# A change to a kernel

A Trainium2 kernel in raw Bass. Each change is traced through the code before it is run; then its result is given, and at the end why.

## The inputs

The reference program's inputs, by name, type and shape:

~~~text
L0_attn_x: float32 [2, 1024, 256]
L0_attn_Wq: float32 [256, 256]
L0_attn_Wk: float32 [256, 256]
L0_attn_Wv: float32 [256, 256]
L0_attn_Wp: float32 [256, 256]
L0_attn_bp: float32 [256]
L0_ffn_W_fc: float32 [1024, 256]
L0_ffn_W_proj: float32 [256, 1024]
L1_attn_wq_a: float32 [192, 256]
L1_attn_q_a_ln_w: float32 [192]
L1_attn_wq_b: float32 [3072, 192]
L1_attn_wkv_a: float32 [128, 256]
L1_attn_kv_a_ln_w: float32 [64]
L1_attn_wkv_b: float32 [4096, 64]
L1_attn_wo: float32 [256, 2048]
L1_ffn_w1: float32 [704, 256]
L1_ffn_w2: float32 [704, 256]
L1_ffn_w3: float32 [256, 704]
~~~

## The kernel

This version passes the check below. Parts that the changes do not touch are left out, as marked.

~~~python
import concourse.bass as bass
from concourse import mybir
from contextlib import ExitStack
F32 = mybir.dt.float32
F32R = mybir.dt.float32r
BF16 = mybir.dt.bfloat16
ALU = mybir.AluOpType
ACT = mybir.ActivationFunctionType
AX = mybir.AxisListType
P = 128
B, T, E = 2, 1024, 256
NT = T // P
# ... lines 13 to 22 left out
TOK_B = TOK_G // 2
# ... lines 24 to 39 left out
LAG = 4
# ... lines 41 to 48 left out
    def sem(self, name):
        s = self.ctx.enter_context(self.nc.semaphore(f"{self.tag}_{name}"))
        self.sems.append(s)
        return s
# ... lines 53 to 95 left out
    seen = []
# ... lines 97 to 113 left out
def dve_low(e, banks, units, high, low):
    for u, (srcs, hi, lo) in enumerate(units):
# ... lines 116 to 119 left out
        e.tensor_tensor(lo, banks[u % len(banks)][0:m, 0:n], hi[0:m].bitcast(F32), ALU.subtract).then_inc(low, 1)
# ... lines 121 to 159 left out
def weights0(nc, C, W, Wq, Wk, Wv, Wp, Wfc, Wproj):
    with Phase(nc, "w0") as ph:
# ... lines 162 to 202 left out
        with nc.Block() as block:
# ... lines 204 to 218 left out
            def _(e):
                link = chained(e, step)
                def ternary(src, dst, came, made):
# ... lines 222 to 230 left out
                    link(e.tensor_tensor(pos[:, :, :], pos[:, :, :], neg[:, :, :], ALU.subtract))
# ... lines 232 to 241 left out
def layer_norm_engines(ph, C, x, came, xn, xt_h, xt_l, banks):
# ... lines 243 to 246 left out
    S = {n: ph.sem(n) for n in ("ln_step", "var_ready", "std_ready", "xn_ready", "turned", "high", "low")}
# ... lines 248 to 251 left out
    def dve(e, link):
        for tt in range(NT):
# ... lines 254 to 256 left out
        for tt in range(NT):
# ... lines 258 to 263 left out
        for tt in range(NT):
            e.tensor_scalar(xn[:, tt, :], x[:, tt, :], mv[:, tt, 0:1], rstd[:, tt:tt + 1],
                            ALU.subtract, ALU.mult).then_inc(S["xn_ready"], 1)
# ... lines 267 to 274 left out
def project0(ph, C, W, b, x_in, xt_h, xt_l, x, qk_d, v_d, bias, bp):
# ... lines 276 to 339 left out
    def project_vector(e, n):
        kind, mt, c = jobs[n]
        if kind == "qk":
            e.wait_ge(high, n + 1)
            at = slice(c * HALF, (c + 1) * HALF)
            e.scalar_tensor_tensor(out=stage_l[:, mt, at], in0=banks[n % 2][:, :], scalar=factor(mt),
                                   in1=stage_h[:, mt, at].bitcast(F32), op0=ALU.mult,
                                   op1=ALU.subtract).then_inc(low, 1)
# ... lines 348 to 353 left out
def feed0(ph, C, W, before, b, xt_h, xt_l, x, bias, acc_d):
# ... lines 355 to 363 left out
        ph.sem(n) for n in ("up", "relu", "squared", "high", "low", "fourth", "joined"))
    down, sums, root, step, biased, added, out = (
        ph.sem(n) for n in ("down", "sums", "root", "step", "biased", "added", "out"))
# ... lines 367 to 431 left out
    def vector(e):
        for tt in range(NT):
            e.tensor_tensor(x[:, tt, :], x[:, tt, :], bias[:, :], ALU.add).then_inc(biased, 1)
        def join(n):
            c, m = jobs[n]
            e.wait_ge(high, n + 1)
            e.tensor_tensor(h_l[:, c, m, :], h[:, n % RING, :], h_h[:, c, m, :].bitcast(F32),
                            ALU.subtract).then_inc(low, 1)
# ... lines 440 to 457 left out
        for tt in range(NT):
# ... lines 459 to 462 left out
        acc = acc_d[b].rearrange("(t p) m -> p t m", p=P)
        for n in range(NT // 2):
            t = slice(2 * n, 2 * n + 2)
            e.wait_ge(added, 2 * n + 2)
            e.dma_start(acc[:, t, :], x[:, t, :]).then_inc(out, 16)
        e.wait_ge(out, 16 * (NT // 2))
    return Programs(tensor=tensor, scalar=scalar, gpsimd=gpsimd, vector=vector, sync=sync)
class Core:
    def __init__(self, heads, groups):
        self.heads, self.groups = heads, groups
        self.steps = [(c, hd, 2 * c + i) for c in range(NQC) for hd in range(heads) for i in range(2)]
        self.SG = len(self.steps)
        self.SI = 2 * self.SG
        self.per_chunk = 2 * heads
        self.pieces = self.per_chunk - 1
        self.out_lag = LAG + 2 + self.pieces
        self.units = [self.n_units(i) for _, _, i in self.steps]
        self.UG = sum(self.units)
    def wide(self, t):
        return sum(self.steps[x % self.SG][2] >= 4 for x in range(t))
    @staticmethod
    def n_units(i):
        return (i + 4) // 4
    def unit0(self, t):
        return t // self.SG * self.UG + sum(self.units[:t % self.SG])
    def iterate(self, e, slot, tail):
        n_it = self.groups // 2
        for t in range(self.SI):
            slot(0, t, False, False)
        for n in range(1, n_it - 1):
            for t in range(self.SI):
                slot(n, t, True, False)
        for t in range(self.SI + tail):
            slot(n_it - 1, t, True, True)
def wait_place(e, core, n, t, later, ot_out):
    tt = t - core.out_lag
    if later and 0 <= tt < core.SI and (tt + 1) % core.per_chunk == 0 and core.steps[tt % core.SG][0] == 0:
        e.wait_ge(ot_out[tt // core.SG], n * 16)
class Soft:
    def __init__(self, ph, core):
        self.core = core
        self.p = ph.sb("p", [P, NPB, T])
        self.pt = ph.sb("pt", [P, 2, core.heads, NT, QC])
        self.nm = ph.sb("nm", [P, NST])
        self.part = ph.sb("part", [P, NST])
        self.halved = ph.sem("halved")
        self.l = ph.sb("l", [P, NST])
        self.rl = ph.sb("rl", [P, NST])
        self.scored = ph.sem("scored")
        self.maxed = ph.sem("maxed")
        self.exped = ph.sem("exped")
        self.recip = ph.sem("recip")
        self.gate = ph.sem("gate")
        self.normed = ph.sem("normed")
        self.turned = ph.sem("turned")
        self.ev_dve = ph.sem("ev_dve")
        self.ev_act = ph.sem("ev_act")
        self.pv = ph.sem("pv")
        self.o_out = ph.sem("o_out")
def softmax_dve(e, C, s, n, t, later):
    core = s.core
    S = n * core.SI + t
    evacuate(e, C, s, n, t, later, 0)
    if t < core.SI:
        c, hd, i = core.steps[t % core.SG]
        e.wait_ge(s.scored, S + 1)
        k = t % NST
        k0, k1 = i // 4 * HALF, (i + 1) * P
        so_far = -MASKED
        if k0:
            so_far = s.part[:, k:k + 1]
            e.tensor_reduce(so_far, C.score[t % 2][:, 0:k0], AX.X, ALU.min).then_inc(s.halved, 1)
            e.wait_ge(s.halved, n * core.wide(core.SI) + core.wide(t + 1))
        tail = C.score[t % 2][:, k0:k1]
        e.tensor_tensor_reduce(out=tail, in0=tail, in1=C.mask_a[:, HALF - (k1 - k0):HALF], scale=1.0,
                               scalar=so_far, op0=ALU.add, op1=ALU.min,
                               accum_out=s.nm[:, k:k + 1]).then_inc(s.maxed, 1)
    if (t >= 1 or later) and t - 1 < core.SI:
        k = (t - 1) % NST
        e.wait_ge(s.exped, S)
# ... lines 543 to 549 stand in the diff
    u0 = core.unit0(tt % core.SI) + (0 if tt >= 0 else -2 * core.UG)
    mine = s.ev_act if parity else s.ev_dve
    cc = tt // core.SG * NQC + c
    for w in range(core.n_units(i)):
        if (u0 + w) % 2 != parity:
            continue
        U = n * 2 * core.UG + u0 + w
        e.wait_ge(s.turned, U + 1)
        if later or cc >= 2:
            e.wait_ge(s.pv, n * 2 * NQC + cc - 1)
        k0, k1 = 4 * w, min(4 * w + 4, i + 1)
        dst = s.pt[:, c % 2, hd, k0:k1, (i % 2) * P:(i % 2 + 1) * P]
        src = C.turn[parity][:, 0:(k1 - k0) * P].rearrange("p (k q) -> p k q", q=P)
        if parity:
            e.activation(dst, src, ACT.Copy).then_inc(mine, 1)
        else:
            e.tensor_copy(dst, src).then_inc(mine, 1)
def softmax_act(e, C, s, n, t, later):
    core = s.core
    S = n * core.SI + t
    evacuate(e, C, s, n, t, later, 1)
    if t < core.SI:
        c, hd, i = core.steps[t % core.SG]
        k = t % NST
        e.wait_ge(s.maxed, S + 1)
        if later or t >= NPB:
            e.wait_ge(s.turned, turned_after(core, n, t - NPB))
        e.activation(s.p[:, t % NPB, 0:(i + 1) * P], C.score[t % 2][:, 0:(i + 1) * P], ACT.Exp,
                     scale=-1.0, bias=s.nm[:, k:k + 1], accum_out=s.l[:, k:k + 1]).then_inc(s.exped, 1)
def turned_after(core, n, t):
    tt = t % core.SI
    return n * 2 * core.UG + core.unit0(tt) + core.units[tt % core.SG] + (0 if t >= 0 else -2 * core.UG)
def softmax_pool(e, s, n, t):
    core = s.core
    c, hd, i = core.steps[t % core.SG]
    k = t % NST
    e.wait_ge(s.recip, n * core.SI + t + 1)
    e.sem_inc(s.gate, 1)
    e.tensor_scalar(s.p[:, t % NPB, 0:(i + 1) * P], s.p[:, t % NPB, 0:(i + 1) * P],
                    s.rl[:, k:k + 1], 1.0, ALU.mult, ALU.mult).then_inc(s.normed, 1)
def softmax_pe(e, C, s, n, t, later, score, value, width):
    core = s.core
    S = n * core.SI + t
    if t < core.SI:
        c, hd, i = core.steps[t % core.SG]
        if later or t >= 2:
            e.wait_ge(s.exped, S - 1)
        buf = C.score[t % 2]
        for k0 in range(0, (i + 1) * P, HALF):
            k1 = min(k0 + HALF, (i + 1) * P)
            products = score(t // core.SG, hd, i, k0, k1)
            for m, (a, bb) in enumerate(products):
                ins = e.matmul(buf[:, k0:k1], a, bb, start=m == 0, stop=m == len(products) - 1)
        ins.then_inc(s.scored, 1)
    if t >= LAG or later:
        tt = t - LAG
        if tt < core.SI:
            c, hd, i = core.steps[tt % core.SG]
            e.wait_ge(s.normed, S - LAG + 1)
            u0 = core.unit0(tt % core.SI) + (0 if tt >= 0 else -2 * core.UG)
            for w in range(core.n_units(i)):
                U = n * 2 * core.UG + u0 + w
                par = (u0 + w) % 2
                if later or u0 + w >= 2:
                    e.wait_ge(s.ev_act if par else s.ev_dve, n * core.UG + (u0 + w) // 2)
                k0, k1 = 4 * w, min(4 * w + 4, i + 1)
                for k in range(k0, k1):
                    ins = e.transpose(C.turn[par][:, (k - k0) * P:(k - k0 + 1) * P],
                                      s.p[:, tt % NPB, k * P:(k + 1) * P], C.ident[:, :])
                ins.then_inc(s.turned, 1)
    for j in range(core.pieces):
        tt = t - LAG - 2 - j
        if not ((tt >= 0 or later) and tt < core.SI and (tt + 1) % core.per_chunk == 0):
            continue
        c = core.steps[tt % core.SG][0]
        g = tt // core.SG
        cc = g * NQC + c
        out = C.out[cc % len(C.out)]
        if j == 0:
            U = core.unit0(tt % core.SI) + core.units[tt % core.SG] + (0 if tt >= 0 else -2 * core.UG)
# ... lines 630 to 642 left out
def softmax_out(e, C, s, n, t, later, place):
    core = s.core
    tt = t - core.out_lag
    if (tt >= 0 or later) and tt < core.SI and (tt + 1) % core.per_chunk == 0:
# ... lines 647 to 692 left out
def attend0(nc, C, qk_d, v_d, ot_d, m_d):
    with Phase(nc, "a0") as ph:
        RM = 48
        raw = [ph.sb(f"raw_{n}", [P, H0, TOK_B]) for n in "qk"]
# ... lines 697 to 730 left out
        normed = ph.sem("normed")
        ot_out = [ph.sem("ot_out0"), ph.sem("ot_out1")]
        a_banks, b_banks, pv_bank, side = C.banks[0:3], C.banks[3:6], C.banks[6], C.banks[7]
        def moves(g):
# ... lines 735 to 738 left out
            return [(m, raw[m][r, :, :].rearrange("p j t -> p t j"), dst.rearrange("p a (t j) -> p (a t) j", j=H0))
# ... lines 740 to 742 left out
        with nc.Block() as block:
            @block.sync
            def _(e):
                def load(g):
                    wait(e, ordered, 3 * g)
                    for m, parts in ((0, (0, 1, 0)), (1, (0, 0, 1))):
                        for blk in range(2):
                            for rep, part in enumerate(parts):
# ... lines 751 to 753 left out
                                e.dma_start(raw[m][r0:r0 + D0, :, :], src[:, :, at:at + TOK_B]).then_inc(landed[m], 16)
# ... lines 755 to 772 left out
                def store(g, c):
                    e.wait_ge(normed, 2 * g + c + 1)
# ... lines 775 to 794 left out
            def _(e):
                e.memset(raw[0][:, :, :], 0.0).then_inc(cleared, 1)
# ... lines 797 to 813 left out
            def _(e):
# ... lines 815 to 844 left out
                def turn_maxima(g, c):
                    e.wait_ge(m_cut, g.of(2, c + 1))
                    wait(e, normed, g.of(2, c - 2))
# ... lines 848 to 861 left out
                def turn_output(g, c):
                    e.wait_ge(o_out, g.of(2, c + 1))
                    if g.n is None and g.w == NG0 - 1:
                        e.wait_ge(normed, g.of(2, c))
# ... lines 866 to 900 left out
            def _(e):
# ... lines 902 to 908 left out
                def cut(g, c):
# ... lines 910 to 920 left out
                    e.tensor_tensor(m_hl[:, :, 1, :, :], src, m_hl[:, :, 0, :, :].bitcast(F32), ALU.subtract).then_inc(m_cut, 1)
# ... lines 922 to 926 left out
                def normalise(g, c):
                    e.wait_ge(turned_back, g.of(2, c + 1))
                    e.wait_ge(ot_out[c], g.of(16, 16))
                    e.tensor_tensor(ot[:, c, :], oraw[:, c, :], side[:, :], ALU.mult).then_inc(normed, 1)
# ... lines 931 to 944 left out
                e.memset(raw[1][:, :, :], 1.0).then_inc(cleared, 1)
# ... lines 946 to 952 left out
            def _(e):
# ... lines 954 to 964 left out
                def output(g, c):
                    e.wait_ge(pv, g.of(KEYS_B, (4, KEYS_B)[c]))
                    wait(e, normed, g.of(2, 2 * c - 1))
# ... lines 968 to 1005 left out
        for sem, value in before:
            e.wait_ge(sem, value)
        for tt in range(NT):
# ... lines 1009 to 1012 left out
        for tt in range(NT):
# ... lines 1014 to 1020 left out
def weights1(ph, C, W, wq_a, wkv_a, w1, w2, w3):
# ... lines 1022 to 1064 left out
    def vector(e):
# ... lines 1066 to 1073 left out
        for m in range(3):
            link(e.tensor_scalar(neg[:, :], flat[m], -1.0, limit[:, m:m + 1], ALU.mult, ALU.is_gt))
            link(e.tensor_scalar(flat[m], flat[m], limit[:, m:m + 1], None, ALU.is_gt))
            link(e.tensor_tensor(flat[m], flat[m], neg[:, :], ALU.subtract))
# ... lines 1078 to 1094 left out
def fuse1(ph, C, W, before, q_ln, wq_b, wkv_b, wo, wf_d):
# ... lines 1096 to 1119 left out
        for n, (hd, odd) in enumerate(((1, 0), (1, 1), (0, 0), (0, 1))):
# ... lines 1121 to 1136 left out
        for sem, value in before.psum_free:
# ... lines 1138 to 1158 left out
    def vector(e):
        e.wait_ge(came, 16 * 9)
        for g in range(NG1):
# ... lines 1162 to 1167 left out
            for k, m in enumerate(sizes):
                e.wait_ge(high, 2 * g + k + 1)
                e.tensor_tensor(wf[0:m, g % 2, k, 1, :], f[0:m, g % 2, k, :], wf[0:m, g % 2, k, 0, :].bitcast(F32),
                                ALU.subtract).then_inc(low, 1)
# ... lines 1172 to 1183 left out
def project1(ph, C, W, b, acc_d, cos, sin, kv_ln, x, xt_h, xt_l, ql_h, ql_l, keys, v):
# ... lines 1185 to 1197 left out
    inverted, pool_step, normed = (ph.sem(n) for n in ("inverted", "pool_step", "l_normed"))
# ... lines 1199 to 1217 left out
        for tt in range(NT):
# ... lines 1219 to 1225 left out
        for tt in range(NT):
            e.wait_ge(product, tt + 1)
            e.activation(lat[:, tt, :], banks[tt % 4][:, 0:LAT], ACT.Copy).then_inc(lat_out, 1)
        for tt in range(NT):
# ... lines 1230 to 1241 left out
    def gpsimd(e):
# ... lines 1243 to 1250 left out
        for k, at in ((kk[0], KL), (kk[1], 0)):
            link(e.tensor_tensor(k[:, :, at:at + R], rot[:, 0, :, :], rot[:, 1, :, :], ALU.subtract))
            link(e.tensor_tensor(k[:, :, at + R:at + 2 * R], rot[:, 2, :, :], rot[:, 3, :, :], ALU.add))
        e.wait_ge(inverted, 1)
        for tt in range(NT):
# ... lines 1256 to 1261 left out
        e.tensor_tensor(kk[1][:, :, KL:2 * KL], vs[:, :, :], weight, ALU.mult).then_inc(normed, 1)
    made = Programs(sync=sync, gpsimd=gpsimd, tensor=tensor, scalar=scalar, vector=vector)
    made.psum_free = [(lat_out, NT)]
    made.units, made.ready = units, [(normed, 1)] * len(units)
# ... lines 1266 to 1270 left out
        for sem, value in before.psum_free:
# ... lines 1272 to 1278 left out
def feed1(ph, C, W, before, b, xt_h, xt_l, x, acc_d):
# ... lines 1280 to 1284 left out
        ph.sem(n) for n in ("up", "gated", "hidden", "high", "low", "down", "added", "out"))
# ... lines 1286 to 1289 left out
        for sem, value in before.psum_free:
# ... lines 1291 to 1295 left out
            t = slice(c * HALF, (c + 1) * HALF)
            for j in range(2):
                w = [W.w12[:, k, (j * HT1 + m) * P:(j * HT1 + m + 1) * P] for k in range(KE)]
                ins = accumulate(e, up_banks[n % 2][j][:, :],
                                 [(w[k], xt[:, k, t]) for k in range(KE) for xt in (xt_h, xt_l)])
            ins.then_inc(up, 1)
        def drop(c):
            e.wait_ge(high, (c + 1) * HT1)
            e.wait_ge(low, (c + 1) * HT1)
            for i in range(4):
                tt = 4 * c + i
                q = slice(i * P, (i + 1) * P)
                accumulate(e, down_bank[tt][:, (tt % 2) * E:(tt % 2 + 1) * E],
                           [(hh[:, m, q], W.w3[:, m, :]) for m in range(HT1) for hh in (h_h, h_l)]).then_inc(down, 1)
        for n in range(len(jobs)):
            lift(n)
            if n >= HT1 and n % HT1 == 1:
                drop(n // HT1 - 1)
        drop(NCH - 1)
    def scalar(e):
        def round_h(n):
            c, m = jobs[n]
            e.wait_ge(hidden, n + 1)
            if c:
                e.wait_ge(down, 4)
            e.activation(h_h[:, m, :], h[:, n % RING, :], ACT.Copy).then_inc(high, 1)
        for n in range(len(jobs)):
            e.wait_ge(up, n + 1)
            if n >= RING:
                e.wait_ge(hidden, n - RING + 1)
            e.activation(gate[:, n % RING, :], up_banks[n % 2][0][:, :], ACT.Sigmoid).then_inc(gated, 1)
            if n >= 1:
                round_h(n - 1)
        round_h(len(jobs) - 1)
    def vector(e):
        def rest_h(n):
            c, m = jobs[n]
            e.wait_ge(high, n + 1)
            if c:
                e.wait_ge(down, 4)
            e.tensor_tensor(h_l[:, m, :], h[:, n % RING, :], h_h[:, m, :].bitcast(F32), ALU.subtract).then_inc(low, 1)
        for n in range(len(jobs)):
            e.wait_ge(gated, n + 1)
            if n >= RING:
                e.wait_ge(high, n - RING + 1)
                e.wait_ge(low, n - RING + 1)
            e.tensor_tensor(h[:, n % RING, :], up_banks[n % 2][1][:, :], gate[:, n % RING, :], ALU.mult).then_inc(hidden, 1)
            if n >= 1:
                rest_h(n - 1)
        rest_h(len(jobs) - 1)
        for tt in range(NT):
            e.wait_ge(down, tt + 1 if tt % 2 else tt + 2)
            e.tensor_tensor(x[:, tt, :], down_bank[tt][:, (tt % 2) * E:(tt % 2 + 1) * E], x[:, tt, :],
                            ALU.add).then_inc(added, 1)
    def sync(e):
        acc = acc_d[b].rearrange("(t p) m -> p t m", p=P)
        for n in range(NT // 2):
            t = slice(2 * n, 2 * n + 2)
            e.wait_ge(added, 2 * n + 2)
            e.dma_start(acc[:, t, :], x[:, t, :]).then_inc(out, 16)
        e.wait_ge(out, 16 * (NT // 2))
    made = Programs(tensor=tensor, scalar=scalar, vector=vector, sync=sync)
    made.psum_free = [(added, NT)]
    return made
PREP = 16
def attend1(nc, C, b, wf_d, rows_cos, rows_sin, ql_h, ql_l, keys, v, ot_d):
    core = Core(G1, NG1)
    assert core.SG == PREP
    with Phase(nc, "a1") as ph:
        s = Soft(ph, core)
        q = [[[ph.sb(f"q{u}{hd}{part}", [P, T], F32R) for part in "hl"] for hd in range(2)] for u in range(2)]
        wf = [ph.sb(f"wf{u}", [P, 3, 2 * P], F32R) for u in range(2)]
        raw, swap = ph.sb("raw", [P, T]), ph.sb("swap", [P, T])
        ct, st = ph.sb("ct", [P, T]), ph.sb("st", [P, T])
        ot = ph.sb("ot", [P, 2, T])
        tables = ph.sem("tables")
        wf_in, ot_out = [ph.sem("wf_in0"), ph.sem("wf_in1")], [ph.sem("ot_out0"), ph.sem("ot_out1")]
        lifted = ph.sem("lifted")
        raw_out = ph.sem("raw_out")
        swapped = ph.sem("swapped")
# ... lines 1376 to 1381 stand in the diff
            return C.banks[k % 4] if isinstance(g, int) and g == 0 else C.prep
        def prep_pe(e, g, u, k, later):
# ... lines 1384 to 1397 stand in the diff
            accumulate(e, place(g, k)[:, :], [
                (wf[u][:, a, m], x[:, kt, t])
                for a, kt, x in ((0, 0, ql_h), (0, 0, ql_l), (1, 0, ql_h), (2, 1, ql_h), (2, 1, ql_l))]).then_inc(lifted, 1)
        def wf_count(g, u):
            return (g - u) * 8 + 16
        def prep_act(e, g, u, k, later):
            if k < 2:
# ... lines 1405 to 1411 stand in the diff
                e.wait_ge(lifted, g * 4 + k + 1)
                t = slice((k - 2) * HALF, (k - 1) * HALF)
                for hd in range(2):
                    r = LAT_ROWS[hd]
                    e.activation(q[u][hd][0][r, t], place(g, k)[r, :], ACT.Copy).then_inc(qhi, 1)
            else:
                hd = k - 4
                r = PE_ROWS[hd]
                e.wait_ge(roped, g * 6 + 6)
                e.activation(q[u][hd][0][r, :], raw[r, :], ACT.Copy).then_inc(qhi, 1)
        def prep_dve(e, g, u, k):
            if k < 4:
                e.wait_ge(qhi, g * 6 + 2 * (k - 1))
                t = slice((k - 2) * HALF, (k - 1) * HALF)
                for hd in range(2):
                    r = LAT_ROWS[hd]
                    e.tensor_tensor(q[u][hd][1][r, t], place(g, k)[r, :], q[u][hd][0][r, t].bitcast(F32),
                                    ALU.subtract).then_inc(qlo, 1)
            else:
                hd = k - 4
# ... lines 1432 to 1438 stand in the diff
                e.wait_ge(swapped, (g + 1) * 64)
                e.tensor_tensor(swap[:, t], swap[:, t], st[:, t], ALU.mult).then_inc(roped, 1)
            elif k < 4:
                e.wait_ge(raw_out, g * 2 + 2)
                e.tensor_tensor(raw[:, t], raw[:, t], ct[:, t], ALU.mult).then_inc(roped, 1)
            else:
                e.wait_ge(roped, g * 6 + k)
# ... lines 1446 to 1452 stand in the diff
                return None
            g = t // PREP
            return n * 2 + g + 1, (g + 1) % 2, at[t % PREP]
        with nc.Block() as block:
            @block.sync
            def _(e):
                def load(g, u, later):
                    if later:
                        e.wait_ge(lifted, (g - 1) * 4)
                    e.dma_start(wf[u][:, :, :].bitcast(F32), wf_d[g]).then_inc(wf_in[u], 16)
                def exchange(g):
                    e.wait_ge(raw_out, (g + 1) * 2)
                    for r in range(0, P, 64):
                        e.dma_start(swap[r:r + 32, :], raw[r + 32:r + 64, :]).then_inc(swapped, 16)
                        e.dma_start(swap[r + 32:r + 64, :], raw[r:r + 32, :]).then_inc(swapped, 16)
                def store(g, u):
                    e.wait_ge(s.o_out, (g + 1) * NQC)
                    e.dma_start(ot_d[b * NG1 + g], ot[:, u, :]).then_inc(ot_out[u], 16)
                load(0, 0, 0)
                e.dma_start(ct[:, :], rows_cos).then_inc(tables, 16)
                e.dma_start(st[:, :], rows_sin).then_inc(tables, 16)
                exchange(0)
                load(1, 1, 0)
                exchange(1)
                for n in range(1, NG1 // 2):
                    load(n * 2, 0, 1)
                    exchange(n * 2)
                    load(n * 2 + 1, 1, 1)
                    store(n * 2 - 2, 0)
                    exchange(n * 2 + 1)
                    store(n * 2 - 1, 1)
                for u in range(2):
                    store(NG1 - 2 + u, u)
                for u in range(2):
                    e.wait_ge(ot_out[u], 16 * (NG1 // 2))
            @block.tensor
            def _(e):
                def score(g, hd, i, k0, k1):
                    qh, ql = q[g][hd]
                    kh, kl = keys[hd]
                    a = slice(i * P, (i + 1) * P)
                    return [(qh[:, a], kh[:, k0:k1]), (ql[:, a], kh[:, k0:k1]), (qh[:, a], kl[:, k0:k1])]
                def value(g, hd, k):
                    return v[:, k, :]
                def slot(n, t, later, last):
# ... lines 1498 to 1504 stand in the diff
                        prep_pe(e, *nxt, True)
                for k in range(4):
                    prep_pe(e, 0, 0, k, False)
                core.iterate(e, slot, core.out_lag + 1)
            @block.vector
            def _(e):
                def slot(n, t, later, last):
                    softmax_dve(e, C, s, n, t, later)
                    nxt = next_pair(n, t, last, AT_DVE)
                    if nxt:
                        prep_dve(e, *nxt)
                for k in (2, 3):
                    prep_dve(e, 0, 0, k)
                e.wait_ge(tables, 32)
                for k in range(6):
                    rotate(e, 0, k)
                for k in (4, 5):
                    prep_dve(e, 0, 0, k)
                core.iterate(e, slot, core.out_lag + 1)
            @block.scalar
            def _(e):
                def place(n, g, c):
                    return ot[:, g % 2, c * QC:(c + 1) * QC]
                def slot(n, t, later, last):
                    wait_place(e, core, n, t, later, ot_out)
                    softmax_out(e, C, s, n, t, later, place)
                    softmax_act(e, C, s, n, t, later)
                    nxt = next_pair(n, t, last, AT_ACT)
                    if nxt:
                        prep_act(e, *nxt, True)
                for k in range(6):
                    prep_act(e, 0, 0, k, False)
                core.iterate(e, slot, core.out_lag + 1)
            @block.gpsimd
            def _(e):
                def slot(n, t, later, last):
                    if t < core.SI:
                        softmax_pool(e, s, n, t)
                    nxt = next_pair(n, t, last, AT_POOL)
# ... lines 1544 to 1549 stand in the diff
    with Phase(nc, "o1") as ph:
        x = ph.sb("x", [P, NT, E])
        ot = ph.sb("ot", [P, NG1, T])
        came = [ph.sem(f"came{i}") for i in range(NT)]
        product, added, out = (ph.sem(n) for n in ("product", "added", "out"))
        with nc.Block() as block:
            @block.sync
            def _(e):
                def pair(a, n):
                    return a[:, 2 * n:2 * n + 2, :]
                acc = acc_d[b].rearrange("(t p) m -> p t m", p=P)
                heads = ot_d[bass.ds(b * NG1, NG1)].rearrange("g p t -> p g t")
                for tt in range(NT):
                    t = slice(tt * P, (tt + 1) * P)
                    e.dma_start(ot[:, :, t], heads[:, :, t]).then_inc(came[tt], 16)
                    if tt % 2 == 0:
                        e.dma_start(pair(x, tt // 2), pair(acc, tt // 2)).then_inc(came[tt], 16)
                for n in range(NT // 2):
                    e.wait_ge(added, 2 * n + 2)
                    e.dma_start(pair(out_d[b].rearrange("(t p) m -> p t m", p=P), n), pair(x, n)).then_inc(out, 16)
                e.wait_ge(out, 16 * (NT // 2))
            @block.tensor
            def _(e):
                for tt in range(NT):
                    e.wait_ge(came[tt], 16 if tt % 2 else 32)
                    accumulate(e, C.banks[tt][:, 0:E],
                               [(ot[:, g, tt * P:(tt + 1) * P], W.wof[:, g, :]) for g in range(NG1)]).then_inc(product, 1)
            @block.vector
            def _(e):
                for tt in range(NT):
                    if tt % 2 == 0:
                        e.wait_ge(came[tt], 32)
                    e.wait_ge(product, tt + 1)
                    e.tensor_tensor(x[:, tt, :], C.banks[tt][:, 0:E], x[:, tt, :], ALU.add).then_inc(added, 1)
class Named:
    pass
def program(nc, x, Wq, Wk, Wv, Wp, bp, Wfc, Wproj, wq_a, q_ln, wq_b, wkv_a, kv_ln, wkv_b, wo, w1, w2, w3,
            cos, sin, rows_cos, rows_sin, out):
    qk_d = nc.dram_tensor("qk_d", (2, 2 * E, B * T), F32).ap()
    v_d = nc.dram_tensor("v_d", (B * T, E), F32).ap()
    ot_d = nc.dram_tensor("ot_d", (NG0, P, T), F32).ap()
    m_d = nc.dram_tensor("m_d", (32, P), F32).ap()
    ot1_d = nc.dram_tensor("ot1_d", (B * NG1, P, T), F32).ap()
    wf_d = nc.dram_tensor("wf_d", (NG1, P, 3, 2 * P), F32).ap()
    acc_d = nc.dram_tensor("acc_d", (B, T, E), F32).ap()
    x_in = x.rearrange("b (t p) e -> b p t e", p=P)
    with ExitStack() as ctx:
        def sb(name, shape, dt=F32):
            return ctx.enter_context(nc.sbuf_tensor(name, shape, dt))
        C = Named()
        psum = ctx.enter_context(nc.psum_tensor("psum", [P, 8, HALF], F32))
        C.banks = [psum[:, i, :] for i in range(8)]
        C.score = [psum[:, 2 * i:2 * i + 2, :].rearrange("p a c -> p (a c)") for i in range(2)]
        C.turn = [C.banks[4], C.banks[5]]
        C.prep = C.banks[7]
        C.out = [C.banks[6]]
        C.ident, C.ones = sb("ident", [P, P]), sb("ones", [P, P])
        C.ident_b, C.mask_b, C.mask_t = (sb(n, [P, P], BF16) for n in ("ident_b", "mask_b", "mask_t"))
        C.mask_a = sb("mask_a", [P, HALF])
        constants(nc, C)
        with ExitStack() as layer:
            def lsb(name, shape, dt=F32):
                return layer.enter_context(nc.sbuf_tensor(name, shape, dt))
            W = Named()
            W.p = lsb("w_p", [P, H0 // G0, E])
            with ExitStack() as dense:
                def dsb(name, shape, dt=F32):
                    return dense.enter_context(nc.sbuf_tensor(name, shape, dt))
                W.qk_h, W.qk_l = dsb("w_qk_h", [P, KE, 2 * E], F32R), dsb("w_qk_l", [P, KE, 2 * E], F32R)
                W.v_h, W.v_l = dsb("w_v_h", [P, KE, E], F32R), dsb("w_v_l", [P, KE, E], F32R)
                W.w1 = dsb("w_1", [P, KE, HID0], F32R)
                W.w2 = dsb("w_2", [P, NH0, E], F32R)
                weights0(nc, C, W, Wq, Wk, Wv, Wp, Wfc, Wproj)
                xb = dsb("xb", [P, NT, E])
                xt_h, xt_l = dsb("xt_h", [P, KE, T], F32R), dsb("xt_l", [P, KE, T], F32R)
                bias = dsb("bias", [P, E])
                with nc.Fori(0, B) as b:
                    with Phase(nc, "d0") as ph:
                        p = project0(ph.part("p0"), C, W, b, x_in, xt_h, xt_l, xb, qk_d, v_d, bias, bp)
                        run(nc, p, feed0(ph.part("f0"), C, W, p, b, xt_h, xt_l, xb, bias, acc_d))
# ... lines 1630 to 1682 left out
~~~

## The check

Each version is built for the chip and then run in the instruction-level simulator with its race detector on. The run must end, and the outputs must be finite and agree with the reference within bounds. A version can fail by a data race, a semaphore race, a deadlock, NaN or inf, wrong values, a read of memory that it has not written, or a refusal by the build. The simulator fills memory that was never written with NaN and refuses most reads of bytes that still belong to an earlier tile. The race detector takes semaphore waits and drains, with what follows from them, as order. Queue order serves between TensorE's matmuls and transposes, except in the row-tile case below; on another engine it does not order a compute instruction's write after an earlier compute instruction's read, whatever the distance. It also counts as data races, when nothing orders them, two engines on one PSUM bank and 32-partition quadrant, reads included; two matmuls from different row tiles of one tiling mode into one bank and quadrant; and two Pool instructions in which different Q7 cores both read or both write the same 16 partitions, the cores being counted from each operand's start partition. A wait on an engine's compute instruction covers its earlier compute instructions. Most reads of SBUF or PSUM bytes last written under another tensor's name are refused, padding included.

## Change 1, to the kernel above

~~~diff
--- before.py
+++ after.py
@@ -543,7 +543,7 @@
         e.reciprocal(s.rl[:, k:k + 1], s.l[:, k:k + 1]).then_inc(s.recip, 1)
 def evacuate(e, C, s, n, t, later, parity):
     core = s.core
-    tt = t - LAG - 1
+    tt = t - LAG - (1 - parity)
     if (tt < 0 and not later) or tt >= core.SI:
         return
     c, hd, i = core.steps[tt % core.SG]
@@ -1376,6 +1376,7 @@
         roped = ph.sem("roped")
         qhi = ph.sem("qhi")
         qlo = ph.sem("qlo")
+        qrest = ph.sem("qrest")
         PE_ROWS = (slice(64, 128), slice(0, 64))
         LAT_ROWS = (slice(0, 64), slice(64, 128))
         def place(g, k):
@@ -1384,14 +1385,14 @@
             if k == 0:
                 e.wait_ge(wf_in[u], wf_count(g, u))
                 if later:
-                    e.wait_ge(qlo, g * 6)
+                    e.wait_ge(qlo, g * 4)
             elif not later:
                 pass
             elif k <= 2:
                 e.wait_ge(raw_out, g * 2 + k)
             else:
                 e.wait_ge(qhi, g * 6 + 2)
-                e.wait_ge(qlo, g * 6 + 2)
+                e.wait_ge(qlo, g * 4 + 2)
             c = k % 2
             m = slice(P, 2 * P) if k < 2 else slice(0, P)
             t = slice(c * HALF, (c + 1) * HALF)
@@ -1405,7 +1406,7 @@
                 e.wait_ge(lifted, g * 4 + k + 1)
                 if later and k == 0:
                     e.wait_ge(qhi, g * 6)
-                    e.wait_ge(qlo, g * 6)
+                    e.wait_ge(qrest, g * 2)
                 t = slice(k * HALF, (k + 1) * HALF)
                 e.activation(raw[:, t], place(g, k)[:, :], ACT.Copy).then_inc(raw_out, 1)
             elif k < 4:
@@ -1432,7 +1433,14 @@
                 r = PE_ROWS[hd]
                 e.wait_ge(qhi, g * 6 + 5 + hd)
                 e.tensor_tensor(q[u][hd][1][r, :], raw[r, :], q[u][hd][0][r, :].bitcast(F32),
-                                ALU.subtract).then_inc(qlo, 1)
+                                ALU.subtract).then_inc(qrest, 1)
+        def rest_pool(e, g, u, hd, done):
+            r = PE_ROWS[hd]
+            e.wait_ge(qhi, g * 6 + 5 + hd)
+            e.wait_ge(s.normed, done)
+            e.tensor_tensor(q[u][hd][1][r, :], raw[r, :], q[u][hd][0][r, :].bitcast(F32),
+                            ALU.subtract).then_inc(qrest, 1)
+            e.wait_ge(qrest, g * 2 + hd + 1)
         def rotate(e, g, k):
             t = slice((k % 2) * HALF, (k % 2 + 1) * HALF)
             if k < 2:
@@ -1446,7 +1454,8 @@
                 e.tensor_tensor(raw[:, t], raw[:, t], swap[:, t], ALU.add).then_inc(roped, 1)
         AT_PE = {0: 0, 2: 1, 4: 2, 6: 3}
         AT_ACT = {0: 0, 2: 1, 4: 2, 6: 3, 12: 4, 13: 5}
-        AT_DVE = {5: 2, 7: 3, 13: 4, 14: 5}
+        AT_DVE = {5: 2, 7: 3}
+        AT_REST = {13: 0, 14: 1}
         AT_POOL = {4: 0, 5: 1, 6: 2, 7: 3, 8: 4, 9: 5}
         def next_pair(n, t, last, at):
             if t >= core.SI or t % PREP not in at or (last and t >= PREP):
@@ -1498,7 +1507,8 @@
                     if t < core.SI and t % PREP == 0:
                         g = t // PREP
                         e.wait_ge(qhi, (n * 2 + g + 1) * 6)
-                        e.wait_ge(qlo, (n * 2 + g + 1) * 6)
+                        e.wait_ge(qlo, (n * 2 + g + 1) * 4)
+                        e.wait_ge(qrest, (n * 2 + g + 1) * 2)
                     softmax_pe(e, C, s, n, t, later, score, value, KL)
                     nxt = next_pair(n, t, last, AT_PE)
                     if nxt:
@@ -1544,6 +1554,9 @@
                     if nxt:
                         g, _, k = nxt
                         rotate(e, g, k)
+                    nxt = next_pair(n, t, last, AT_REST)
+                    if nxt:
+                        rest_pool(e, *nxt, n * core.SI + t + 1)
                 e.wait_ge(tables, 32)
                 core.iterate(e, slot, 0)
 def output1(nc, C, W, b, ot_d, acc_d, out_d):
~~~

### Trace

1. The hunks in order.
   - `evacuate`: `tt = t - LAG - (1 - parity)`. Parity 1 (ScalarE, bank 5 = `C.turn[1]`, `ev_act`) moves from lag 5 to lag 4. Parity 0 (VectorE, bank 4) keeps lag 5.
   - New semaphore `qrest`.
   - `prep_pe`: `qlo` thresholds change from 6 to 4 per group.
   - `prep_act`, k = 0: `qlo, g * 6` becomes `qrest, g * 2`.
   - `prep_dve`, k = 4, 5: increments `qrest`. New `rest_pool` on GpSimd.
   - `AT_DVE` loses 13 and 14; `AT_REST` gains them.
   - PE slot start: `qlo` at 4 per group plus `qrest` at 2 per group.
   - The Pool slot calls `rest_pool` with `n * core.SI + t + 1`.

2. Shapes for the evacuation. `PREP == core.SG` gives 16 steps, with two heads and four chunks of four steps. So `SI` is 32, `per_chunk` 4, `pieces` 3, `out_lag` 9. Steps of chunks 0 and 1 have one unit each; chunks 2 and 3 have two. `UG` is 8 + 16 = 24, an even number, so unit parity survives a group and a trip.

3. Does ScalarE in slot t now wait on something PE produces only after ScalarE's own slot t? It waits `s.turned, U + 1` for step t-4, which PE transposes in its slot t. Before that PE needs `e.wait_ge(s.exped, S - 1)`, that is exp t-2 from ScalarE slot t-2, and `s.normed, S - LAG + 1`, softmax t-4. Pool's softmax t-4 needs `recip` from VectorE slot t-3, which needs exp t-4. PE's bank reuse needs unit u-2; a step has at most one unit per parity, so u-2 belongs to an earlier step. ScalarE evacuated that in slot t-1 or earlier, and VectorE evacuates step t-5 first thing in its slot t, from PE slot t-1. No edge returns to ScalarE slot t.

4. The other wait there is `s.pv, n * 2 * NQC + cc - 1`. For chunk cc, the first step 4cc is evacuated by ScalarE in slot 4cc+4. Chunk cc-2 ends at step 4cc-5; its pieces run on PE at slots 4cc+1, 4cc+2 and 4cc+3, ahead of slot 4cc+4's transposes. Its j = 0 piece may wait for the output bank, freed by `softmax_out` of chunk cc-3 in ScalarE slot 4(cc-3)+3+9 = 4cc, earlier again. The lines that place the `pv` increment (630 to 642) are left out; even at the last piece the order holds.

5. Do any units get lost at the seams? Trip n = 0, parity 1 handles steps 0 to 27 (t = 4 to 31). Trip 1, t = 0 gives tt = -4, hence step 28 with `u0` reduced by 48; U counts on without a gap. In the last trip step 31 is evacuated at t = 35, under `SI + tail` = 42. At the first use, t = 4 is unit 0, parity 0, which ScalarE skips; t = 5 is unit 1. Every `ev_act` count keeps its value. Bank 5 is read after `turned` and rewritten after `ev_act`, so the earlier read makes no bank conflict.

6. `qlo` counts. `prep_dve` for k = 2 and 3 increments twice each, so 4 per group. PE k = 0 of group g waits 4g: groups 0 to g-1 finished. For g = 1 that is 4, all from the prologue. At k = 3 it waits 4g+2, both reads of the k = 2 result. ScalarE's reads of the bank are covered: k = 3 VectorE work waits `qhi, g * 6 + 4`.

7. `qrest` counts. Group 0: VectorE k = 4, 5 bring it to 2. Group 1: Pool brings 3 at t = 13 and 4 at t = 14. PE at n = 0, t = 16 waits `qrest` 4, `qlo` 8, `qhi` 12, which match. Two engines increment one semaphore; can Pool's first increment meet a wait for 2? Pool waits `qhi` 11, made by ScalarE k = 4 of group 1, and ScalarE k = 0 of that group already passed `qrest` 2. VectorE's increments therefore precede Pool's, and the question closes.

8. Deadlock through `rest_pool`. At slot 13 Pool waits `qhi` 6g+5, ScalarE slot 12, whose k = 4 waits `roped` 6g+6 from Pool slot 9. At slot 14 it waits 6g+6 from ScalarE slot 13. Pool's softmax 14 needs VectorE slot 15, which needs PE slot 15 scores and exp 14. PE slot 16 waits on Pool slot 14; nothing in that chain needs PE slot 16. `done` is S+1, incremented by `softmax_pool` just before in the same slot, and hd = 0, 1 waits 2g+1, 2g+2, its own increments. No cycle.

9. Pool's cores. `PE_ROWS[0]` is 64:128, so counted from the start partition cores 0 to 3 take rows 64 to 127, while the full-height `softmax_pool` gives those rows to cores 4 to 7. The Trainium skill's GPSIMD page says consecutive Pool instructions are no barrier between cores and asks for a semaphore wait. Before the new instruction stands `e.wait_ge(s.normed, done)`, covering the softmax and earlier rotations; after it stands the `qrest` wait, so the next softmax also starts behind it.

10. Bytes and legality. All three operands are SBUF with the same rows, so GpSimd's lack of PSUM access is not touched. `raw` was finished by rotations (`roped` 6g+6, then `qhi`), and `q[u][hd][0][r]` by the very copy that `qhi` counts. The output's earlier readers are PE scores of group g-2; ScalarE k = 0 to 3 wait `lifted` from PE instructions issued after them, and the Pool reaches that through `qhi`. The Trainium skill states that matmuls complete in program order. The PE consumers wait `qrest`.

11. What did the replaced waits cover? ScalarE k = 0 overwrites `raw`; its last readers are the rest subtractions, now under `qrest, g * 2`. Overwriting `q[u][hd][0]` lower or upper rows needs VectorE's reads of group g-2: `lifted` follows PE's `qlo, g * 4`, and Pool's reads fall under `qrest`. VectorE's later score reads are bounded by `maxed` then `exped`, not by `qlo`. No write is left bare.

12. Forecast. The riskiest new access is the half-height Pool subtraction beside full-height softmax instructions; the `normed` wait ahead and the `qrest` wait behind close it. The next is ScalarE's lag of 4, whose producers need nothing from ScalarE slot t or later. The remaining doubt is the unprinted piece code and the builder's handling of a Pool output in F32R. A pass is expected.

Verdict before the run: it passes the check (chance of passing: 88 in 100).

### Result

The version passed the check. It also gave the right result on a Trainium2 chip.

## Why change 1 passed

A near version failed with a data race:

~~~text
RaceCondition: Serialization hazard (Pool instruction with Q7 core 4 reading SBUF partitions 64-79 then Pool instruction with Q7 core 0 reading SBUF partitions 64-79): the earlier instruction is Pool instruction #135 and engine Pool is only synchronized with Pool instructions through #131 when the current instruction issues; two Q7 cores both reading, or both writing, the same 16 SBUF partitions at the same time can corrupt data and hang the Pool engine (seen on trn2 hardware). Make the Pool engine wait for the earlier instruction's completion before it issues the current one.
Earlier instruction:
[cut]
~~~

From that version to this one (the hunks that bear on the fault; 5 others are left out):

~~~diff
--- before.py
+++ after.py
@@ -1433,12 +1434,12 @@
                 e.wait_ge(qhi, g * 6 + 5 + hd)
                 e.tensor_tensor(q[u][hd][1][r, :], raw[r, :], q[u][hd][0][r, :].bitcast(F32),
-                                ALU.subtract).then_inc(qlo, 1)
-        def rest_pool(e, g, u, hd):
+                                ALU.subtract).then_inc(qrest, 1)
+        def rest_pool(e, g, u, hd, done):
             r = PE_ROWS[hd]
             e.wait_ge(qhi, g * 6 + 5 + hd)
-            if g:
-                e.wait_ge(qlo, g * 6 + 4 + hd)
+            e.wait_ge(s.normed, done)
             e.tensor_tensor(q[u][hd][1][r, :], raw[r, :], q[u][hd][0][r, :].bitcast(F32),
-                            ALU.subtract).then_inc(qlo, 1)
+                            ALU.subtract).then_inc(qrest, 1)
+            e.wait_ge(qrest, g * 2 + hd + 1)
         def rotate(e, g, k):
             t = slice((k % 2) * HALF, (k % 2 + 1) * HALF)
@@ -1555,5 +1557,5 @@
                     nxt = next_pair(n, t, last, AT_REST)
                     if nxt:
-                        rest_pool(e, *nxt)
+                        rest_pool(e, *nxt, n * core.SI + t + 1)
                 e.wait_ge(tables, 32)
                 core.iterate(e, slot, 0)
~~~

The change could most easily have broken at the half-height Pool subtraction. The message states the rule: two Q7 cores must not both read the same 16 partitions at once, and Pool must wait for the earlier instruction. By the check, cores count from each operand's start partition. `PE_ROWS[0]` is `slice(64, 128)`, so core 0 takes partitions 64-79. The full-height `softmax_pool` gives those rows to core 4.

`e.wait_ge(s.normed, done)`, with `n * core.SI + t + 1`, waits for the softmax just before the subtraction. `e.wait_ge(qrest, g * 2 + hd + 1)` puts the next softmax behind it.

The near version had only the `qhi` wait and `e.wait_ge(qlo, g * 6 + 4 + hd)`. For group 1 and `hd` 0 that `qlo` wait is for 10: six from group 0 and VectorE's four. None of these needs the slot 13 softmax. The message's core 4, then core 0, on 64-79 fits that softmax and then the `hd` 0 subtraction. This pair is likely, since the instructions are known only by number. That the trailing wait alone prevents the reverse pair is not run.

ScalarE's shorter lag holds because the waits ahead of PE's transposes in slot t, such as exp t-2, Pool's softmax t-4 and the bank's earlier evacuation, need nothing from ScalarE slot t or later.

The trace in hindsight. Step 9 decided it: it found the differing core maps and named both waits, and the message confirms that hazard. The numbers recount: `SI` 32, `UG` 24, `out_lag` 9, tail end 42, pieces at 4cc+1 to 4cc+3, group 1 waits of `qhi` 12, `qlo` 8 and `qrest` 4.

Step 4 leaned on left-out lines for the `pv` increment and the output bank. The pass settles that doubt for this schedule, and the builder's acceptance of the F32R output on Pool. The chip's right result is reported separately.

To carry over. When a partial-height instruction with a nonzero start partition moves to Pool beside full-height ones, count the Q7 cores from each operand's start. Then check for a completion wait both before and after it.
